# A change to a kernel

A Trainium2 kernel in raw Bass. Each change is traced through the code before it is run; then its result is given, and at the end why.

## The inputs

From the reference program:

~~~python
kernel_name = 'mk_seq_preln_d2_jaxref_r8_a732f0'
~~~

The reference program's inputs, by name, type and shape:

~~~text
L0_attn_resid_pre: float32 [2, 512, 256]
L0_attn_W_Q: float32 [16, 256, 128]
L0_attn_W_K: float32 [16, 256, 128]
L0_attn_W_V: float32 [16, 256, 128]
L0_attn_W_O: float32 [16, 128, 256]
L0_attn_b_Q: float32 [16, 128]
L0_attn_b_K: float32 [16, 128]
L0_attn_b_V: float32 [16, 128]
L0_attn_b_O: float32 [256]
L0_ffn_gate_weight: float32 [16, 256]
L0_ffn_expert_bias: float32 [16]
L0_ffn_gate_proj: float32 [16, 128, 256]
L0_ffn_up_proj: float32 [16, 128, 256]
L0_ffn_down_proj: float32 [16, 256, 128]
L0_ffn_shared_gate: float32 [128, 256]
L0_ffn_shared_up: float32 [128, 256]
L0_ffn_shared_down: float32 [256, 128]
L1_attn_q_w: float32 [256, 256]
L1_attn_k_w: float32 [256, 256]
L1_attn_v_w: float32 [256, 256]
L1_attn_q_b: float32 [256]
L1_attn_k_b: float32 [256]
L1_attn_v_b: float32 [256]
L1_attn_out_w: float32 [256, 256]
L1_attn_out_b: float32 [256]
L1_ffn_gate_w: float32 [16, 256]
L1_ffn_expert_bias: float32 [16]
L1_ffn_w_gate: float32 [16, 128, 256]
L1_ffn_w_up: float32 [16, 128, 256]
L1_ffn_w_down: float32 [16, 256, 128]
L1_ffn_sw_gate: float32 [128, 256]
L1_ffn_sw_up: float32 [128, 256]
L1_ffn_sw_down: float32 [256, 128]
~~~

## The kernel

This version passes the check below. Parts that the changes do not touch are left out, as marked.

~~~python
import itertools
from contextlib import ExitStack
import numpy as np
import concourse.bass as bass
from concourse import mybir
ALU = mybir.AluOpType
ACT = mybir.ActivationFunctionType
AX = mybir.AxisListType
F32 = mybir.dt.float32
F32R = mybir.dt.float32r
BF16 = mybir.dt.bfloat16
P = 128
B, S, D = 2, 512, 256
T = B * S
NT = T // P
QT = S // P
DC = D // P
BANK = 512
LN_EPS = 1e-5
H0, DH0 = 16, 128
N0 = B * H0
SCALE0 = float(1.0 / np.sqrt(DH0))
E, I = 16, 128
TOPK = 4
GROUPS, GROUP_KEEP = 4, 2
GSIZE = E // GROUPS
RENORM_EPS = (1e-20, 0.0)
ROUTE_SCALE = (2.5, 1.0)
BIG = 3.0e38
H1, DH1 = 16, 16
SCALE1 = float(DH1) ** -0.5
PAIRS = H1 // 2
N1 = B * PAIRS
STK = 64
ROWS_S = 3 * DH1
ROWS_M = ROWS_S + 2
PARTS = ((0, 0), (1, 0), (0, 1))
EW_SLOTS = 5
RAW_SLOTS = 3
class Tiles:
    pass
def fp(ap):
    return ap.bitcast(F32)
def build_program(nc, a, out):
    es = ExitStack()
    with es:
        sems = {}
        def sem(name):
            if name not in sems:
                sems[name] = es.enter_context(nc.semaphore(name))
            return sems[name]
        cursor = [(nc.sbuf_base + 31) // 32 * 32]
        def sb(name, shape, dt=F32):
            t = nc.alloc_sbuf_tensor_at(name, shape, dt, offset=cursor[0])
            size = int(np.prod(shape[1:])) * (2 if dt == BF16 else 4)
            cursor[0] += (size + 31) // 32 * 32
            return t
# ... lines 58 to 101 left out
        def ffn_large(r, f):
            r.ew = [sb(f"ew{f}_{p}", [P, EW_SLOTS, 3 * D], F32R) for p in ("hi", "lo")]
            r.cwb = sb(f"cwb{f}", [P, 3, S])
            r.gu = sb(f"gu{f}", [P, 2, S])
            r.guw = sb(f"guw{f}", [P, 2, S])
            r.hid_at = cursor[0]
            r.hid = [sb(f"hid{f}_{p}", [P, 2, S], F32R) for p in ("hi", "lo")]
# ... lines 109 to 133 left out
        ff = [Tiles(), Tiles()]
# ... lines 135 to 173 left out
        ps = es.enter_context(nc.psum_tensor("ps", [P, 8, BANK], F32))
        cw_dram = [nc.dram_tensor(f"cw_dram{k}", (E, T), F32).ap() for k in range(2)]
        stk_dram = [nc.dram_tensor(f"stk_{t}", (N1 * P, S), F32).ap() for t in ("q", "k")]
        def known(v):
            return isinstance(v, int)
        def wait(eng, name, value):
            if not known(value) or value > 0:
                eng.wait_ge(sem(name), value)
        def valid(n, count):
            return not known(n) or 0 <= n < count
# ... lines 184 to 197 left out
        def ln_xn(dve, k, h):
            dve.wait_ge(sem("ln_rstd"), 2 * k + h + 1)
            for t in range(h * QT, (h + 1) * QT):
                dve.tensor_scalar(xn[:, t, :], x[:, t, :], meanvar[:, t, 0:1], rstd[:, t:t + 1],
                                  ALU.subtract, ALU.mult).then_inc(sem("xn"), 1)
        RING_T = ((2, 0), (2, 1), (3, 0))
        def ln_bank(k, h, c):
            if (k, h) in RING_T:
                return BANK_OF["xT", DC * (2 * k + h) + c]
            return {(0, 0): 4, (0, 1): 0, (1, 0): 5, (1, 1): 0, (3, 1): 2}[k, h] + c
        def ln_low(dve, k, h):
            for c in range(DC):
                g = DC * h + c
                dve.wait_ge(sem("xT_hi"), 2 * DC * k + g + 1)
                dve.tensor_tensor(xT_lo[:, c, h * S:(h + 1) * S], ps[:, ln_bank(k, h, c), :],
                                  fp(xT_hi[:, c, h * S:(h + 1) * S]), ALU.subtract).then_inc(sem("xT_lo"), 1)
        def ln_pool(pool, k, halves=(0, 1)):
            if k == 0 and 0 in halves:
                pool.memset(minus_half[:, :], -0.5).then_inc(sem("half"), 1)
                pool.wait_ge(sem("half"), 1)
            for h in halves:
                pool.wait_ge(sem("ln_var"), 2 * k + h + 1)
                pool.tensor_tensor(rstd[:, h * QT:(h + 1) * QT], vareps[:, h * QT:(h + 1) * QT], minus_half[:, h * QT:(h + 1) * QT],
                                   ALU.pow).then_inc(sem("ln_rstd"), 1)
        def ln_pe(pe, k, halves=(0, 1)):
            if k == 0:
                pe.wait_ge(sem("ident"), 16)
            for h in halves:
                for c in range(DC):
                    pe.wait_ge(sem("xn"), k * NT + QT * (h + 1))
                    if (k, h) in RING_T:
                        bank_wait(pe, "xT", DC * (2 * k + h) + c)
                    for t in range(QT):
                        last = pe.transpose(ps[:, ln_bank(k, h, c), t * P:(t + 1) * P],
                                            xn[:, h * QT + t, c * P:(c + 1) * P], ident[:, :])
                    last.then_inc(sem("xT_ps"), 1)
        def ln_act(act, k, halves=(0, 1)):
            for half in halves:
                for c in range(DC):
                    act.wait_ge(sem("xT_ps"), 2 * DC * k + DC * half + c + 1)
                    act.activation(xT_hi[:, c, half * S:(half + 1) * S], ps[:, ln_bank(k, half, c), :], ACT.Copy).then_inc(sem("xT_hi"), 1)
        ROW = [slice(S - P * (qi + 1), S) for qi in range(QT)]
        QORDER = (3, 2, 0, 1)
        SPOT = {3: (4, 0), 2: (3, 0), 0: (3, 3 * P), 1: (2, 0)}
        TSPOT = {0: (7, 0), 1: (3, P), 3: (3, 0), 2: (4, 2 * P)}
        TGROUP = ((0,), (1, 3), (2,))
        def of_tile(n, qi):
            return QT * (n - 1) + QORDER.index(qi) + 1
        def of_pair(n, t):
            return 2 * (n - 1) + t + 1
        def of_group(n, g):
            return len(TGROUP) * (n - 1) + g + 1
# ... lines 250 to 380 left out
        def wv_high(act, i):
            if valid(i + 4, N0):
                n = i + 4
                wait(act, "wv_ld", 16 * (n + 1))
                wait(act, "v_ps", i + 2 - odd())
                act.activation(wv[0][:, slot_of(4), :, odd(), :], wv_raw[:, :, :], ACT.Copy).then_inc(sem("wv_hi"), 1)
        def v_rows(dve, i):
            if valid(pair_head(i), N0):
                n = pair_head(i)
                col = (n % H0 if known(n) else n - batch[0] * H0) * DH0
                wait(dve, "v_ps", halves_by(i))
                wait(dve, "pv", i - odd())
                if known(i) and i in (-2, 2):
                    dve.wait_ge(sem("bv_rows"), 1 if i < 0 else 2)
                dve.tensor_tensor(v0[:, slot_of(2 - odd()), 2 * odd():2 * odd() + 2, :],
                                  ps[:, 2, :].rearrange("p (t d) -> p t d", t=2),
                                  bv_rows[:, bass.ds(col, 2 * DH0)].unsqueeze(1).broadcast_to([P, 2, 2 * DH0]),
                                  ALU.add).then_inc(sem("v0"), 1)
# ... lines 399 to 472 left out
            def head(n):
                return n % H0 if known(n) else n - batch[0] * H0
# ... lines 475 to 496 left out
        def par(ahead):
            return (quarter[0] + ahead) % 2
        def odd():
            return quarter[0] % 2
        def slot_of(ahead):
            return (quarter[0] + ahead) // 2 % 2
        def pair_head(i):
            return i + 2 - odd()
        def halves_by(i):
            return i + 3
# ... lines 507 to 521 left out
        def a0_at_sp(sp, i):
            if i == H0:
                ffn_sp(sp, 0)
            if i == N0 - 3:
                ew_load(sp, 0, RAW_SLOTS)
        def ones_sp(sp, t, g):
            rows = stk_dram[t].rearrange("(b h r) s -> b h r s", b=B, r=STK)
            sp.wait_ge(sem("ones"), 1)
            for h in range(B):
                sp.dma_start(rows[h, g * H1 // 2:(g + 1) * H1 // 2, ROWS_S:STK, :],
                             fp(ones_r[:, :])).then_inc(sem("ones_st"), 16)
        def a0_at_pool(pool, i):
# ... lines 534 to 551 left out
            if N0 - 4 <= i <= N0 - 2:
                pool.wait_ge(sem("rden"), i + 2)
                ew_low(pool, 0, i - (N0 - 4))
            if i == N0 - 2:
                ew_low(pool, 0, 3)
            if i == N0:
                wait_f(pool, 0, "cw", 1)
                ew_low(pool, 0, 4)
                ln_pool(pool, 1, (1,))
                ew_low(pool, 0, 5)
        def warm(pe, count, bank, src):
            for _ in range(count):
                pe.matmul(ps[:, bank, :], src[:, 0:P], src[:, 0:S], start=True, stop=True)
        def bias_rows(pe, k):
            for h in range(8 * k, 8 * k + 8):
                last = pe.transpose(ps[:, BV_BANK[k] + h % 8 // 4, h % 4 * P:(h % 4 + 1) * P],
                                    bqkv0[:, 2, h:h + 1].broadcast_to([P, P]), ident[:, :])
            last.then_inc(sem("bv_ps"), 1)
        def bias_rows_act(act, k):
            act.wait_ge(sem("bv_ps"), k + 1)
            act.activation(bv_rows[:, 8 * k * DH0:8 * (k + 1) * DH0], ps[:, BV_BANK[k]:BV_BANK[k] + 2, :].rearrange("p b s -> p (b s)"),
                           ACT.Copy).then_inc(sem("bv_rows"), 1)
# ... lines 574 to 607 left out
        def a0_at_act(act, i):
            if N0 - 5 <= i < N0 and i != N0 - 2:
                ew_high_act(act, 0, i - (N0 - 5))
            if i == -3:
# ... lines 612 to 679 left out
        BV_BANK = (2, 0)
        routes = {}
        M = E + 1
        ITEMS = [(m, h) for h in range(2) for m in range(M)]
        NI = len(ITEMS)
        ROUTED = list(itertools.accumulate(int(m > 0) for m, _ in ITEMS))
        LAG3 = 9
        LOOP_AT = 4
        SPLIT_AHEAD = 2
        CWB_SLOTS = 3
        SPREAD = (3, 0)
        SPREAD_BANK = (1, 0, 1)
        GU_BANKS = ((5, 6), (4, 7))
        GU_LATE = (2, 3)
        SCORET_BANK = {(0, 0): 2, (0, 1): 1, (1, 0): 7, (1, 1): 1}
        Y_BANK = {(0, 0): (2, 3), (0, 1): (0, 1), (1, 0): (4, 7), (1, 1): (0, 1)}
        CWT_BANK = {(0, 0): 0, (0, 1): 1, (1, 0): 7, (1, 1): 3}
        GATE_UP = slice(0, 2 * D)
        DOWN = slice(2 * D, 3 * D)
        T1_AT, LOGIT_AT, ROUTE_AT, CW1_AT = ((4, 10), (5, 11), (9, 12), (14, 16))
        TANH_ITEMS = (4, 5)
        ROUTE_PARTS = (4, 3)
        PAIR_UNTIL = 20
        PER_LAYER = {"gw_ld": 16, "ebias_ld": 32, "gw_hi": 1, "gw_lo": 1, "score_ps": 2, "score_e": 2, "scoreT_ps": 2, "score_rd": 2, "cw": 2, "cwT_ps": 2, "cwT": 2,
                     "cw_st": 32, "ew_lo": NI, "gate": NI, "up": NI, "silu": NI - TANH_ITEMS[0], "gu": NI, "guw": 2 * E,
                     "hid_hi": NI, "hid_lo": NI, "y": NI}
        PER_LAYER |= {f"ew_ld{k}": 16 * len(range(k, NI, RAW_SLOTS)) for k in range(RAW_SLOTS)}
        PER_LAYER |= {f"cwb_ld{k}": 16 * len(range(k + SPREAD[0], 2 * E, CWB_SLOTS)) for k in range(CWB_SLOTS)}
        def wait_f(eng, f, name, value):
            if value > 0:
                eng.wait_ge(sem(name), value + f * PER_LAYER[name])
        def half_of(t, h):
            return t[:, h * S:(h + 1) * S]
        def ready_f(eng, f, i):
            if ITEMS[i][0] > 0:
                wait_f(eng, f, "guw", ROUTED[i])
            else:
                wait_f(eng, f, "gu", i + 1)
        def downs_at(i):
            if i < LAG3:
                return (i - 3,)
            return (i - 3, i - 2) if i == LAG3 else (i - 2,)
        def gu_pair(f, i):
            if f == 0:
                return GU_BANKS[i % 2 if i < PAIR_UNTIL else 0]
            return GU_LATE if i >= M and i % 2 else GU_BANKS[0]
        def gu_before(f, i):
            same = [p for p in range(i) if gu_pair(f, p) == gu_pair(f, i)]
            return same[-1] + 1 if same else 0
        def ew_load(sp, f, i):
            wait_f(sp, f, "ew_lo", i + 1 - RAW_SLOTS)
            sp.dma_start(ew_raw[:, i % RAW_SLOTS, :], a[f"ew{f}"][ITEMS[i][0]]).then_inc(sem(f"ew_ld{i % RAW_SLOTS}"), 16)
        def ffn_sp(sp, f):
            sp.dma_start(gw_raw[:, :, :], a[f"gw{f}"]).then_inc(sem("gw_ld"), 16)
            sp.dma_start(ebias[:, :], a[f"ebias{f}"].partition_broadcast(P)).then_inc(sem("ebias_ld"), 16)
            sp.dma_start(lower4[:, :], a["lower4"].partition_broadcast(P)).then_inc(sem("ebias_ld"), 16)
            for i in range(RAW_SLOTS):
                ew_load(sp, f, i)
        def ffn_sp_run(sp, f):
            def cwb_load(r):
                h, m = divmod(r, E)
                if r >= SPREAD[f] + CWB_SLOTS:
                    wait_f(sp, f, "guw", r + 1 - CWB_SLOTS)
                sp.dma_start(ff[f].cwb[:, r % CWB_SLOTS, :], cw_dram[f][m, h * S:(h + 1) * S].partition_broadcast(P)
                             ).then_inc(sem(f"cwb_ld{r % CWB_SLOTS}"), 16)
            def cw_store(h):
                wait_f(sp, f, "cwT", h + 1)
                sp.dma_start(half_of(cw_dram[f], h), small.cwT[:, :]).then_inc(sem("cw_st"), 16)
                wait_f(sp, f, "cw_st", 16 * (h + 1))
            for i in range(RAW_SLOTS + (f == 0), 2 * RAW_SLOTS):
                ew_load(sp, f, i)
            cw_store(0)
            for r in range(SPREAD[f], SPREAD[f] + CWB_SLOTS):
                cwb_load(r)
            for i in range(2 * RAW_SLOTS, 3 * RAW_SLOTS - 1):
                ew_load(sp, f, i)
            for i, (m, h) in enumerate(ITEMS):
                if i == CW1_AT[f]:
                    cw_store(1)
                    for r in range(E, ROUTED[i - 1] + 2):
                        cwb_load(r)
                if m > 0 and SPREAD[f] + CWB_SLOTS <= ROUTED[i] + 1 < (E if i < CW1_AT[f] else 2 * E):
                    cwb_load(ROUTED[i] + 1)
                if f == 0:
                    a1_row_sp(sp, i)
                if LOOP_AT <= i + 1 and i + SPLIT_AHEAD + RAW_SLOTS < NI:
                    ew_load(sp, f, i + SPLIT_AHEAD + RAW_SLOTS)
        def logits(pe, f, h):
            pe.wait_ge(sem("xT_lo"), DC * (2 * (2 * f + 1) + h + 1))
            if h == 0:
                wait_f(pe, f, "gw_lo", 1)
            if (f, h) == (1, 0):
                bank_wait(pe, "logits", 0)
            for j in range(3 * DC):
                c, (pw, px) = j // 3, PARTS[j % 3]
                last = pe.matmul(ps[0:E, Y_BANK[f, h][0], :], small.gw[pw][:, c, :], half_of((xT_hi, xT_lo)[px][:, c, :], h),
                                 start=j == 0, stop=j == 3 * DC - 1)
            last.then_inc(sem("score_ps"), 1)
        def score_turn(pe, f, h):
            wait_f(pe, f, "score_e", h + 1)
            if (f, h) == (1, 0):
                bank_wait(pe, "scoreT", 0)
            for t in range(QT):
                last = pe.transpose(ps[:, SCORET_BANK[f, h], t * E:(t + 1) * E], small.sexp[:, t * P:(t + 1) * P], ident[0:E, 0:E])
            last.then_inc(sem("scoreT_ps"), 1)
        def cw_turn(pe, f, h):
            wait_f(pe, f, "cw", h + 1)
            if (f, h) == (0, 0):
                pe.wait_ge(sem("x_add"), 3)
            if (f, h) == (1, 0):
                bank_wait(pe, "cwT", 0)
            for t in range(QT):
                last = pe.transpose(ps[0:E, CWT_BANK[f, h], t * P:(t + 1) * P], small.cw[:, h, t, :], ident[:, :])
            last.then_inc(sem("cwT_ps"), 1)
        def cw_spread(pe, i):
            pe.wait_ge(sem("cwT"), 1)
            pe.wait_ge(sem("x_add"), 4)
            if i == 3:
                pe.wait_ge(sem("guw"), 1)
            r = ROUTED[i] - 1
            pe.matmul(ps[:, SPREAD_BANK[r], :], ident[0:E, r:r + 1].broadcast_to([E, P]), small.cwT[:, :],
                      start=True, stop=True).then_inc(sem("cw_spread"), 1)
        def cw_weighted(dve, i):
            r = ROUTED[i] - 1
            dve.wait_ge(sem("cw_spread"), r + 1)
            dve.wait_ge(sem("gu"), i + 1)
            if i >= 2:
                dve.wait_ge(sem("hid_lo"), i - 1)
            dve.tensor_tensor(ff[0].guw[:, i % 2, :], ff[0].gu[:, i % 2, :], ps[:, SPREAD_BANK[r], :], ALU.mult).then_inc(sem("guw"), 1)
        def gate(pe, f, i):
            m, h = ITEMS[i]
            pe.wait_ge(sem("xT_lo"), DC * (2 * (2 * f + 1) + h + 1))
            wait_f(pe, f, "ew_lo", i + 1)
            silu_done(pe, f, gu_before(f, i))
            if (f, i) == (1, 0):
                pe.wait_ge(sem("max"), TILES)
            if (f, i) == (1, M):
                wait_f(pe, f, "cwT", 2)
            for j in range(3 * DC):
                c, (pw, px) = j // 3, PARTS[j % 3]
                last = pe.matmul(ps[:, gu_pair(f, i)[0], :], ff[f].ew[pw][:, i % EW_SLOTS, c * P:(c + 1) * P],
                                 half_of((xT_hi, xT_lo)[px][:, c, :], h), start=j == 0, stop=j == 3 * DC - 1)
            last.then_inc(sem("gate"), 1)
        def up(pe, f, i):
            m, h = ITEMS[i]
            wait_f(pe, f, "gu", gu_before(f, i))
            for j in range(3 * DC):
                c, (pw, px) = j // 3, PARTS[j % 3]
                last = pe.matmul(ps[:, gu_pair(f, i)[1], :], ff[f].ew[pw][:, i % EW_SLOTS, (DC + c) * P:(DC + c + 1) * P],
                                 half_of((xT_hi, xT_lo)[px][:, c, :], h), start=j == 0, stop=j == 3 * DC - 1)
            last.then_inc(sem("up"), 1)
        def down(pe, f, i):
            m, h = ITEMS[i]
            wait_f(pe, f, "hid_lo", i + 1)
            if m == 0:
                wait_f(pe, f, "score_rd", h + 1)
                wait_f(pe, f, "cwT", h + 1 if (f, h) != (0, 0) else 0)
                if (f, h) == (1, 0):
                    pe.wait_ge(sem("znT"), QUADS - 1)
            for t in range(QT):
                for j, (pw, px) in enumerate(PARTS):
                    last = pe.matmul(ps[:, Y_BANK[f, h][t // 2], t % 2 * D:(t % 2 + 1) * D], ff[f].hid[px][:, i % 2, t * P:(t + 1) * P],
                                     ff[f].ew[pw][:, i % EW_SLOTS, DOWN], start=m == 0 and t % 2 == 0 and j == 0,
                                     stop=m == M - 1 and j == 2, skip_group_check=True)
            last.then_inc(sem("y"), 1)
        def row_pe(pe, f, i):
            if (f, i) == (1, 5):
                a1_last_pv(pe)
            gate(pe, f, i)
            if i == LOGIT_AT[f] + 1:
                score_turn(pe, f, 1)
            if f == 0:
                a1_row_pe(pe, i, 0)
            if (f, i) == (0, 4):
                cw_spread(pe, 3)
            up(pe, f, i)
            if f == 0:
                a1_row_pe(pe, i, 1)
            else:
                a1_tail_pe(pe, i)
            if (f, i) == (0, T1_AT[0]):
                wait_f(pe, f, "guw", 3)
                ln_pe(pe, 1, (1,))
            if i == LOGIT_AT[f]:
                logits(pe, f, 1)
            if i == CW1_AT[f]:
                cw_turn(pe, f, 1)
            for d in downs_at(i):
                down(pe, f, d)
            if (f, i) == (1, T1_AT[1]):
                ln_pe(pe, 3, (1,))
            if (f, i) == (0, ROW_T):
                ln_pe(pe, 2, (0,))
        def ffn_pe(pe, f, start):
            for i in range(start, NI):
                row_pe(pe, f, i)
            down(pe, f, NI - 2)
            if f == 0:
                a1_row_pe(pe, NI, 0)
            down(pe, f, NI - 1)
            if f == 0:
                a1_row_pe(pe, NI, 1)
        def score_exp(act, f, h):
            wait_f(act, f, "score_ps", h + 1)
            if 2 * f + h > 0:
                act.wait_ge(sem("scoreT_ps"), 2 * f + h)
            act.activation(small.sexp[:, :], ps[0:E, Y_BANK[f, h][0], :], ACT.Exp, scale=-1.0).then_inc(sem("score_e"), 1)
        def silu_of(act, f, i):
            wait_f(act, f, "gate", i + 1)
            if i >= 2:
                ready_f(act, f, i - 2)
            if i < TANH_ITEMS[f]:
                act.activation(ff[f].gu[:, i % 2, :], ps[:, gu_pair(f, i)[0], :], ACT.Tanh, scale=0.5).then_inc(sem("tanh"), 1)
            else:
                act.activation(ff[f].gu[:, i % 2, :], ps[:, gu_pair(f, i)[0], :], ACT.Silu).then_inc(sem("silu"), 1)
        def silu_done(eng, f, n):
            if n > TANH_ITEMS[f]:
                wait_f(eng, f, "silu", n - TANH_ITEMS[f])
            elif n > 0:
                eng.wait_ge(sem("gate_half"), TANH_ITEMS[0] * f + n)
        def silu_by_tanh(dve, f, i):
            half = ff[f].gu[:, i % 2, :]
            dve.wait_ge(sem("tanh"), TANH_ITEMS[0] * f + i + 1)
            dve.scalar_tensor_tensor(out=half, in0=half, scalar=1.0, in1=ps[:, gu_pair(f, i)[0], :],
                                     op0=ALU.add, op1=ALU.mult).then_inc(sem("gate_half"), 1)
        def hid_high(act, f, i):
            ready_f(act, f, i)
            wait_f(act, f, "y", i - 1)
            act.activation(ff[f].hid[0][:, i % 2, :], ff[f].guw[:, i % 2, :], ACT.Copy).then_inc(sem("hid_hi"), 1)
        def cw_take(act, f, h):
            wait_f(act, f, "cwT_ps", h + 1)
            if 2 * f + h > 0:
                act.wait_ge(sem("cw_st"), 16 * (2 * f + h))
            act.activation(small.cwT[:, :], ps[0:E, CWT_BANK[f, h], :], ACT.Copy).then_inc(sem("cwT"), 1)
        def ew_high(eng, f, i):
            wait_f(eng, f, f"ew_ld{i % RAW_SLOTS}", 16 * (i // RAW_SLOTS + 1))
            wait_f(eng, f, "y", i + 1 - EW_SLOTS)
        def ew_high_act(act, f, i):
            ew_high(act, f, i)
            act.activation(ff[f].ew[0][:, i % EW_SLOTS, :], ew_raw[:, i % RAW_SLOTS, :], ACT.Copy).then_inc(sem("ew_hi_act"), 1)
        def row_act(act, f, i):
            if (f, i) == (1, TAIL_ZT):
                read_out(act, QUADS - 1)
            if i > LAG3:
                hid_high(act, f, i - 1)
# ... lines 925 to 933 left out
            if i <= LAG3:
                hid_high(act, f, i - 1)
            if i + SPLIT_AHEAD < NI:
                ew_high_act(act, f, i + SPLIT_AHEAD)
            if f == 0:
                a1_row_act(act, i)
            if (f, i) == (1, T1_AT[1]):
                ln_act(act, 3, (1,))
        def ffn_act(act, f, start):
            for i in range(start, NI):
                row_act(act, f, i)
            hid_high(act, f, NI - 1)
            if f == 0:
                a1_row_act(act, NI)
        def ew_low(pool, f, i):
            pool.wait_ge(sem("ew_hi_act"), f * NI + i + 1)
            pool.tensor_tensor(ff[f].ew[1][:, i % EW_SLOTS, :], ew_raw[:, i % RAW_SLOTS, :], fp(ff[f].ew[0][:, i % EW_SLOTS, :]),
                               ALU.subtract).then_inc(sem("ew_lo"), 1)
        def gw_low(pool, f):
            wait_f(pool, f, "gw_hi", 1)
            pool.tensor_tensor(small.gw[1][:, :, :], gw_raw[:, :, :], fp(small.gw[0][:, :, :]), ALU.subtract).then_inc(sem("gw_lo"), 1)
            if f == 0:
                pool.memset(small.runs[:, :, :, :].rearrange("p k t e -> p (k t e)"), 0.0).then_inc(sem("route0"), 1)
        def weighted(pool, f, i):
            if ITEMS[i][0] == 0:
                return
            r = ROUTED[i] - 1
            wait_f(pool, f, f"cwb_ld{r % CWB_SLOTS}", 16 * ((r - SPREAD[f]) // CWB_SLOTS + 1))
            wait_f(pool, f, "gu", i + 1)
            wait_f(pool, f, "hid_lo", i - 1)
            pool.tensor_tensor(ff[f].guw[:, i % 2, :], ff[f].gu[:, i % 2, :], ff[f].cwb[:, r % CWB_SLOTS, :],
                               ALU.mult).then_inc(sem("guw"), 1)
        def row_pool(pool, f, i):
            if (f, i) == (0, ROW_STATS):
                ln_pool(pool, 2, (0,))
            weighted(pool, f, i)
            if i + SPLIT_AHEAD < NI:
                ew_low(pool, f, i + SPLIT_AHEAD)
            if (f, i) == (1, T1_AT[1] - 2):
                ln_pool(pool, 3, (1,))
            if f == 0:
                a1_row_pool(pool, i)
        def ffn_pool(pool, f, start):
            for i in range(start, NI):
                row_pool(pool, f, i)
        def gw_high(dve, f):
            wait_f(dve, f, "gw_ld", 16)
            dve.tensor_copy(small.gw[0][:, :, :], gw_raw[:, :, :]).then_inc(sem("gw_hi"), 1)
        def gated(dve, f, i):
            if i < TANH_ITEMS[f]:
                silu_by_tanh(dve, f, i)
            silu_done(dve, f, i + 1)
            wait_f(dve, f, "up", i + 1)
            dst = ff[f].gu
            if ITEMS[i][0] == 0:
                wait_f(dve, f, "hid_lo", i - 1)
                dst = ff[f].guw
            if i < TANH_ITEMS[f]:
                dve.scalar_tensor_tensor(out=dst[:, i % 2, :], in0=ff[f].gu[:, i % 2, :], scalar=0.5, in1=ps[:, gu_pair(f, i)[1], :],
                                         op0=ALU.mult, op1=ALU.mult).then_inc(sem("gu"), 1)
            else:
                dve.tensor_tensor(dst[:, i % 2, :], ff[f].gu[:, i % 2, :], ps[:, gu_pair(f, i)[1], :], ALU.mult).then_inc(sem("gu"), 1)
        def hid_low(dve, f, i):
            wait_f(dve, f, "hid_hi", i + 1)
            dve.tensor_tensor(ff[f].hid[1][:, i % 2, :], ff[f].guw[:, i % 2, :], fp(ff[f].hid[0][:, i % 2, :]),
                              ALU.subtract).then_inc(sem("hid_lo"), 1)
        def y_to_x(dve, f, h):
            wait_f(dve, f, "y", M * (h + 1))
            for k in range(2):
                t = QT * h + 2 * k
                dve.tensor_tensor(x[:, t:t + 2, :], x[:, t:t + 2, :],
                                  ps[:, Y_BANK[f, h][k], :].rearrange("p (t d) -> p t d", t=2), ALU.add).then_inc(sem("x_add"), 1)
        def row_dve(dve, f, i, route):
            if i == ROW_STATS:
                y_to_x(dve, f, 0)
                if f == 0:
                    ln_stats(dve, 2, 0)
            if f == 0:
                a1_row_dve(dve, i, 0)
            if i > LAG3:
                hid_low(dve, f, i - 1)
            gated(dve, f, i)
            if (f, i) == (0, T1_AT[0]):
                ln_low(dve, 1, 1)
            if f == 1:
                a1_tail_dve(dve, i)
            if i <= LAG3:
                hid_low(dve, f, i - 1)
            if f == 0:
                a1_row_dve(dve, i, 1)
            if ROUTE_AT[f] <= i < ROUTE_AT[f] + ROUTE_PARTS[f]:
                next(route)
            if (f, i) == (1, T1_AT[1] - 1):
                ln_xn(dve, 3, 1)
            if (f, i) == (1, T1_AT[1]):
                ln_low(dve, 3, 1)
            if (f, i) == (0, ROW_T):
                ln_low(dve, 2, 0)
        def ffn_dve(dve, f, route, start):
            for i in range(start, NI):
                row_dve(dve, f, i, route)
            hid_low(dve, f, NI - 1)
            if f == 0:
                a1_row_dve(dve, NI, 0)
            y_to_x(dve, f, 1)
            if f == 0:
                a1_row_dve(dve, NI, 1)
        def ffn_route(dve, f):
            done = [1 - f]
            def then(ins):
                ins.then_inc(sem(f"route{f}"), 1)
                done[0] += 1
            def prev():
                dve.wait_ge(sem(f"route{f}"), done[0])
# ... lines 1048 to 1128 left out
        QUADS = N1 // 2
        HEADS = 4
        TILES = QUADS * HEADS * QT
        STEPS = QUADS * QT
        SLOTS = 6
        LEAD = 7
        WARM_MAX = range(26, 32)
        LOW_DVE = 4
        S_BANKS = 3
        S_BANK = (3, 0, 1)
        PV_BANK = 2
        TAKEN_AT, ZT_AT, ZC_AT = 1, 1, 2
        ZT_TAIL, ZC_TAIL = 2, 3
        ROW_STATS, ROW_T = 19, 20
        ROW_GROUP = {21: ((0, 0), (0, 1)), 22: ((1, 0), (1, 1)), 23: ((2, 0), (2, 1)), 24: ((3, 0),), 25: ((3, 1),)}
        ROW_V = {25: 0, 26: 1}
        ROW_HIGH = {22: 0, 23: 1, 24: 2, 26: 3}
        ROW_LEAD = {27: -7, 28: -6, 29: -5, 30: -4, 31: -3, 32: -2, NI: -1}
        ROW_STACK = {23: 0, 24: 1, 26: 2, 27: 3}
        ROW_LOADS = {25: (0, 4), 29: (4, SLOTS)}
        ROW_BO, ROW_ONE = 27, 8
        STEP_T1 = 3
        STEP_GROUP = {(4, 1): (4, 0), (4, 3): (4, 1), (5, 1): (5, 0), (5, 3): (5, 1), (7, 2): (6, 0), (8, 2): (6, 1),
                      (9, 3): (7, 0), (10, 3): (7, 1)}
        STEP_HIGH = {5: 4, 6: 5, 9: 6, 11: 7}
        STEP_V = {(12, 2): 2, (13, 2): 3}
        STEP_BO = 6
        STEP_Y = {19: (0, 1), 20: (2, 3)}
        STEP_LN, STEP_T0, STEP_LOGIT = 21, 24, 25
        STEP_SPLIT = {21: 0, 22: 1, 23: 2, 27: 3, 28: 4}
        STEP_ITEM = {26: 0, 27: 1, 29: 2, 30: 3, 31: 4}
        STEP_CWT = 28
        TAIL_ZT, TAIL_ZC, TAIL_Y = 5, 6, 7
        def tile_at(n):
            quad, r = divmod(n, HEADS * QT)
            return quad, r // 8 * 2 + r % 2, r % 8 // 2
        def head_rows(quad, j, count):
            pair = 2 * quad + j // 2
            return pair % SLOTS, slice(j % 2 * STK, j % 2 * STK + count)
        def has_tile(k):
            return k + LEAD < TILES // HEADS
        def taken_at(k, j):
            return (k + 3) // QT if j == TAKEN_AT and (k + 3) % QT == 0 and 0 <= k + 3 < STEPS else None
        def zT_at(k, j):
            return k // QT - 1 if j == ZT_AT and k % QT == 1 and k > QT else None
        def zc_at(k, j):
            return k // QT // 2 - 1 if j == ZC_AT and k % QT == 2 and k > QT and k // QT % 2 == 0 else None
        ROW_RING = (2, 3, 4, 7)
        STEP_RING = (4, 5, 6, 7)
        LATE_BANK = {("zT", 5): 4, ("zc", 2): 7, ("zT", 6): 7, ("logits", 0): 4, ("scoreT", 0): 7, ("cwT", 0): 7}
        def bank_order():
            order = []
            def step(k, j):
# ... lines 1182 to 1191 left out
                if (k, j) in STEP_V:
                    order.append(("v", STEP_V[k, j]))
            for i in range(ROW_T, NI + 1):
                for j in range(2):
                    if i in ROW_LEAD:
# ... lines 1197 to 1229 left out
        ORDER, BANK_OF = bank_order()
        DONE_BY = {"max": "max", "taken": "nmT", "zT": "znT", "zc": "zc", "qk": "rs", "v": "v1", "y": "y_add", "xT": "xT_lo",
                   "logits": "score_e", "scoreT": "score_rd", "cwT": "cwT"}
        def bank_wait(eng, kind, n):
            place = ORDER.index((kind, n))
            same = [entry for entry in ORDER[:place] if BANK_OF[entry] == BANK_OF[kind, n]]
            if same:
                kind, n = same[-1]
                eng.wait_ge(sem(DONE_BY[kind]), n + 1 + (2 if kind in ("logits", "scoreT", "cwT") else 0))
        ONES_AT = {4: (0, 0), 5: (0, 1), 6: (1, 0), 7: (1, 1)}
# ... lines 1240 to 1255 left out
        def load(sp, n):
            for t, dst in enumerate((qs, ks)):
                sp.dma_start(fp(dst[:, n % SLOTS, :]), stk_dram[t][n * P:(n + 1) * P, :]).then_inc(sem(f"stage_ld{n % SLOTS}"), 16)
        def maxima(sp, quad):
            sp.wait_ge(sem("nmT"), quad + 1)
            for pair in range(2):
                for part in range(2):
                    sp.dma_start(fp(qs[ROWS_S + part:P:STK, (2 * quad + pair) % SLOTS, :]),
                                 fp(nmT[part * 16 + pair * 8:part * 16 + pair * 8 + 8, quad % 2, :])
                                 ).then_inc(sem(f"nm_st{quad % 2}"), 16)
        def a1_row_sp(sp, i):
# ... lines 1267 to 1272 left out
            if i == TAB1_AT:
                for dst, name in ((cos1, "cos1"), (sin1, "sin1")):
                    sp.dma_start(dst[:, :], a[name]).then_inc(sem("tab1"), 16)
                sp.dma_start(b1[:, :, :], a["b1"]).then_inc(sem("tab1"), 16)
                sp.dma_start(bv1[:, :], a["bv1"].partition_broadcast(P)).then_inc(sem("tab1"), 16)
            if i in ROW_STACK:
                stack(sp, ROW_STACK[i])
            if i in ROW_LOADS:
                sp.wait_ge(sem("stk_st"), 16 * 3 * (2 if ROW_LOADS[i][0] == 0 else 4))
                sp.wait_ge(sem("ones_st"), 16 * 8)
                for n in range(*ROW_LOADS[i]):
                    load(sp, n)
            if i == NI - 1:
                maxima(sp, 0)
        def loads_after(sp, quad):
            sp.wait_ge(sem("st_ps"), HEADS * QT * (quad + 1))
            for n in range(2 * quad + SLOTS, 2 * quad + SLOTS + 2):
                load(sp, n)
# ... lines 1291 to 1310 left out
        def group_pe(pe, g, sw):
# ... lines 1312 to 1316 left out
            if g == 0:
                wait_f(pe, 0, "gu", PAIR_UNTIL)
            for j in range(3 * DC):
                ch, (pw, px) = j // 3, PARTS[j % 3]
# ... lines 1321 to 1323 left out
        def v_pe(pe, v):
            bank_wait(pe, "v", v)
            pe.wait_ge(sem("w1_lo"), 5)
            for t2 in range(2):
                t = 2 * v + t2
                for j in range(3 * DC):
                    ch, (pw, px) = j // 3, PARTS[j % 3]
                    last = pe.matmul(ps[:, BANK_OF["v", v], t2 * D:(t2 + 1) * D], (xT_hi, xT_lo)[px][:, ch, t * P:(t + 1) * P],
                                     w1[pw][:, 4, ch, :], start=j == 0, stop=j == 3 * DC - 1)
            last.then_inc(sem("v1_ps"), 1)
        def maximum_pe(pe, n):
            quad, j, qi = tile_at(n)
            slot, rows = head_rows(quad, j, ROWS_S)
            if n % 8 == 0:
                pe.wait_ge(sem(f"stage_ld{slot}"), 32 * ((2 * quad + j // 2) // SLOTS + 1))
            bank_wait(pe, "max", n)
            if n in WARM_MAX:
                warm(pe, 2, BANK_OF["max", n], xT_hi[:, 0, :])
            pe.matmul(ps[:, BANK_OF["max", n], :], qs[rows, slot, qi * P:(qi + 1) * P], ks[rows, slot, :],
                      start=True, stop=True).then_inc(sem("s1"), 1)
        def taken_pe(pe, quad):
            pe.wait_ge(sem("nm_lo"), quad + 1)
            bank_wait(pe, "taken", quad)
            pe.transpose(ps[0:2 * HEADS * QT, BANK_OF["taken", quad], 0:P], fp(nm_s[:, quad % 2, :]), ident[:, :]
                         ).then_inc(sem("nmT_ps"), 1)
        def zT_pe(pe, quad):
            pe.wait_ge(sem("zst"), quad + 1)
            if quad < QUADS - 1:
                bank_wait(pe, "zT", quad)
            bank = BANK_OF["zT", quad] if quad < QUADS - 1 else ZT_TAIL
            for i in range(QT):
                last = pe.transpose(ps[:, bank, i * P:(i + 1) * P], zst[:, quad % 2, i * P:(i + 1) * P], ident[:, :])
            last.then_inc(sem("zT"), 1)
        def zc_pe(pe, ch):
            pe.wait_ge(sem("znT"), 2 * ch + 2)
            if ch < B * DC - 1:
                bank_wait(pe, "zc", ch)
            bank = BANK_OF["zc", ch] if ch < B * DC - 1 else ZC_TAIL
            for i in range(QT):
                last = pe.transpose(ps[:, bank, i * P:(i + 1) * P], znT[:, i, :, :].rearrange("p a b -> p (a b)"), ident[:, :])
            last.then_inc(sem("zcT"), 1)
# ... lines 1365 to 1377 left out
        def a1_row_pe(pe, i, part):
            if part == 1:
                for g, sw in ROW_GROUP.get(i, ()):
                    group_pe(pe, g, sw)
                if i in ROW_V:
                    v_pe(pe, ROW_V[i])
            if i in ROW_LEAD:
                for j in (0, 1) if part == 0 else (2, 3):
                    slot_pe(pe, ROW_LEAD[i], j)
        def y_pe(pe, t, bank, col):
            for ch in range(DC):
                last = pe.matmul(ps[:, bank, col:col + D], zc[:, t // QT * DC + ch, t % QT * P:(t % QT + 1) * P], w1_raw[:, 5, ch, :],
                                 start=ch == 0 and col == 0, stop=ch == DC - 1, skip_group_check=True)
            last.then_inc(sem("y1"), 1)
        def pv_pe(pe, s, j):
            quad, kt = divmod(s, QT)
            if s == 0 and j == 0:
                pe.wait_ge(sem("max"), HEADS * LEAD)
            if kt == 0 and j == 0:
                pe.wait_ge(sem("vx_one"), quad // QT + 1)
                wait(pe, "zst", quad)
                pe.wait_ge(sem("v1"), quad // QT * 2 + 2)
            pe.wait_ge(sem("e1"), HEADS * s + j + 1)
            pe.matmul(ps[2 * DH1 * j:2 * DH1 * (j + 1), PV_BANK, :], vx[quad // QT][:, kt, HEADS * (quad % QT) + j, :],
                      e1[:, s % 2 * HEADS + j, :], start=kt == 0, stop=kt == QT - 1, skip_group_check=True).then_inc(sem("pv1"), 1)
        def a1_last_pv(pe):
            for j in range(HEADS):
                pv_pe(pe, STEPS - 1, j)
        def a1_tail_pe(pe, i):
            if i == TAIL_ZT:
                pe.wait_ge(sem("e1"), HEADS * STEPS)
                zT_pe(pe, QUADS - 1)
            if i == TAIL_ZC:
                zc_pe(pe, B * DC - 1)
            if i == TAIL_Y:
                pe.wait_ge(sem("zc"), B * DC)
                for t in range(QT):
                    y_pe(pe, QT + t, t // 2, t % 2 * D)
        def a1_pe(pe):
            def scores(n):
                s, j = divmod(n, HEADS)
                quad, kt = divmod(s, QT)
                slot_at, rows = head_rows(quad, j, ROWS_M)
                if kt == 0 and j == 0:
                    pe.wait_ge(sem(f"nm_st{quad % 2}"), 64 * (quad // 2 + 1))
                if n == 0:
# ... lines 1424 to 1431 left out
            for s in range(STEPS):
# ... lines 1433 to 1436 left out
                for j in range(HEADS):
# ... lines 1438 to 1442 left out
                    if (s, j) == (STEP_LOGIT + 1, 0):
                        score_turn(pe, 1, 0)
                    if item is not None and j == 0:
                        gate(pe, 1, item)
                    if item is not None and j == 2:
                        up(pe, 1, item)
                for n, t in enumerate(STEP_Y.get(s, ())):
# ... lines 1450 to 1462 left out
        def high(act, g):
            t, mt, h = GROUPS1[g]
            act.wait_ge(sem("rr"), g + 1)
            if g == 4:
                act.wait_ge(sem("stk_st"), 16 * 3 * 4)
            act.activation(qk1[0][:, t, mt, :], rr[:, g % 2, :], ACT.Copy).then_inc(sem("qk1_hi"), 1)
        def take(act, quad):
            act.wait_ge(sem("nmT_ps"), quad + 1)
            wait(act, f"nm_st{quad % 2}", 64 * (quad // 2))
            act.activation(nmT[:, quad % 2, :], ps[0:2 * HEADS * QT, BANK_OF["taken", quad], 0:P], ACT.Copy).then_inc(sem("nmT"), 1)
        def chunk(act, ch):
            act.wait_ge(sem("zcT"), ch + 1)
            act.activation(zc[:, ch, :], ps[:, BANK_OF["zc", ch] if ch < B * DC - 1 else ZC_TAIL, :], ACT.Copy).then_inc(sem("zc"), 1)
        def read_out(act, quad):
            act.wait_ge(sem("pv1"), HEADS * QT * (quad + 1))
            wait(act, "zT", quad - 1)
            act.activation(zst[:, quad % 2, :], ps[:, PV_BANK, :], ACT.Copy).then_inc(sem("zst"), 1)
        def w1_high(act, part):
            act.wait_ge(sem(f"w1_ld{part // 2}"), 32)
            act.activation(w1[0][:, part, :, :], w1_raw[:, part, :, :], ACT.Copy).then_inc(sem("w1_hi"), 1)
        def w1_low(dve, part):
            dve.wait_ge(sem("w1_hi"), part + 1)
            dve.tensor_tensor(w1[1][:, part, :, :], w1_raw[:, part, :, :], fp(w1[0][:, part, :, :]),
                              ALU.subtract).then_inc(sem("w1_lo"), 1)
        def a1_row_act(act, i):
            if i in W1_AT:
                w1_high(act, W1_AT[i])
            if i == ROW_T:
                ln_act(act, 2, (0,))
            if i in ROW_HIGH:
                high(act, ROW_HIGH[i])
            if i in ROW_LEAD and taken_at(ROW_LEAD[i], TAKEN_AT) is not None:
                take(act, taken_at(ROW_LEAD[i], TAKEN_AT))
        def a1_tail_act(act, i):
            if i == TAIL_ZC:
                chunk(act, B * DC - 1)
        def a1_act(act):
            for s in range(STEPS):
                for j in range(HEADS):
# ... lines 1502 to 1504 left out
                    act.activation(e1[:, s % 2 * HEADS + j, :], ps[:, S_BANK[n % S_BANKS], :], ACT.Exp, scale=SCALE1).then_inc(sem("e1"), 1)
                    if j == 1 and s % QT == 0 and s > 0:
                        read_out(act, s // QT - 1)
                if taken_at(s, TAKEN_AT) is not None:
# ... lines 1509 to 1535 left out
        def low(eng, g):
            t, mt, h = GROUPS1[g]
            eng.wait_ge(sem("qk1_hi"), g + 1)
            eng.tensor_tensor(qk1[1][:, t, mt, :], rr[:, g % 2, :], fp(qk1[0][:, t, mt, :]),
                              ALU.subtract).then_inc(sem("qk1_lo_dve" if g < LOW_DVE else "qk1_lo_pool"), 1)
        def rotated(pool, g):
            pool.wait_ge(sem("rs"), 2 * (g + 1))
            wait(pool, "qk1_hi", g - 1)
            if g - 2 < LOW_DVE:
                wait(pool, "qk1_lo_dve", g - 1)
            else:
                wait(pool, "qk1_lo_pool", g - 1 - LOW_DVE)
            pool.tensor_tensor(rr[:, g % 2, :], rc[:, g % 2, :], rs[:, g % 2, :], ALU.add).then_inc(sem("rr"), 1)
        def x_bias(pool, h):
            pool.wait_ge(sem("xn"), 2 * NT + QT * (h + 1))
            pool.tensor_tensor(x[:, h * QT:(h + 1) * QT, :], x[:, h * QT:(h + 1) * QT, :],
                               bo_row[:, 1, :].unsqueeze(1).broadcast_to([P, QT, D]), ALU.add).then_inc(sem("x_bo"), 1)
        def a1_row_pool(pool, i):
            if i == ROW_ONE:
                for h in range(B):
                    if h == 0:
                        pool.memset(vx[h][:, :, :, DH1:2 * DH1], 1.0).then_inc(sem("vx_one"), 1)
            if i in ROW_GROUP and ROW_GROUP[i][-1][1] == 1:
                rotated(pool, ROW_GROUP[i][-1][0])
            if i == ROW_BO:
                x_bias(pool, 0)
        def a1_pool(pool):
            ln_pool(pool, 2, (1,))
            ln_xn(pool, 2, 1)
            pool.memset(vx[1][:, :, :, DH1:2 * DH1], 1.0).then_inc(sem("vx_one"), 1)
            for g in range(4, 8):
                rotated(pool, g)
                low(pool, g)
                if g == 5:
                    x_bias(pool, 1)
            ln_pool(pool, 3, (0,))
            ln_xn(pool, 3, 0)
            gw_low(pool, 1)
            for i in range(3):
                ew_low(pool, 1, i)
            for i in range(3, 5):
                ew_low(pool, 1, i)
            for i in range(1, 5):
                weighted(pool, 1, i)
                if i in (2, 4):
                    ew_low(pool, 1, 4 + i // 2)
        def group_dve(dve, g, sw):
            t, mt, h = GROUPS1[g]
            dst, table = ((rc, cos1), (rs, sin1))[sw]
            dve.wait_ge(sem("qk1_ps"), 2 * g + sw + 1)
            wait(dve, "rr", g - 1)
            if (g, sw) == (0, 0):
                dve.wait_ge(sem("tab1"), 16 * 4)
            dve.scalar_tensor_tensor(out=dst[:, g % 2, :], in0=ps[:, BANK_OF["qk", 2 * g + sw], :],
                                     scalar=b1[:, 2 * t + sw, mt:mt + 1], in1=table[:, :],
                                     op0=ALU.add, op1=ALU.mult).then_inc(sem("rs"), 1)
        def v_dve(dve, v):
            dve.wait_ge(sem("v1_ps"), v + 1)
            dve.tensor_tensor(vx[v // 2][:, v % 2 * 2:v % 2 * 2 + 2, :, 0:DH1],
                              ps[:, BANK_OF["v", v], :].rearrange("p (t h d) -> p t h d", t=2, h=H1),
                              bv1[:, :].rearrange("p (h d) -> p h d", h=H1).unsqueeze(1).broadcast_to([P, 2, H1, DH1]),
                              ALU.add).then_inc(sem("v1"), 1)
        def maximum_dve(dve, n):
# ... lines 1599 to 1603 left out
            if n % (HEADS * QT) == HEADS * QT - 1:
# ... lines 1605 to 1608 left out
                dve.tensor_tensor(nm_s[:, quad % 2, 16:32], nm1[:, quad % 2, :], fp(nm_s[:, quad % 2, 0:16]),
                                  ALU.subtract).then_inc(sem("nm_lo"), 1)
        def normal(dve, quad):
            zt = ps[:, BANK_OF["zT", quad] if quad < QUADS - 1 else ZT_TAIL, :].rearrange("p (i j d) -> p i j d", i=QT, j=HEADS)
            dve.wait_ge(sem("zT"), quad + 1)
            dve.reciprocal(rd[:, :, :], zt[:, :, :, DH1]).then_inc(sem("rd"), 1)
            dve.wait_ge(sem("rd"), quad + 1)
            wait(dve, "zcT", quad // 2)
            dve.tensor_tensor(znT[:, :, quad % 2, :].rearrange("p i (j d) -> p i j d", j=HEADS), zt[:, :, :, 0:DH1],
                              rd[:, :, :].unsqueeze(3).broadcast_to([P, QT, HEADS, DH1]), ALU.mult).then_inc(sem("znT"), 1)
        def slot_dve(dve, k, j):
            if has_tile(k):
                maximum_dve(dve, HEADS * (k + LEAD) + j)
            if zT_at(k, j) is not None:
                normal(dve, zT_at(k, j))
            if (k, j) in STEP_GROUP:
                group_dve(dve, *STEP_GROUP[k, j])
            if (k, j) in STEP_V:
                v_dve(dve, STEP_V[k, j])
        def a1_row_dve(dve, i, part):
            if part == 0 and i == ROW_T:
                ln_xn(dve, 2, 0)
            if part == 1:
# ... lines 1632 to 1642 left out
        def a1_tail_dve(dve, i):
            if i == TAIL_ZT:
                normal(dve, QUADS - 1)
            if i == TAIL_Y + 1:
                ln_stats(dve, 3, 1)
            if i == TAIL_Y:
                for k in range(2):
                    t = QT + 2 * k
                    dve.wait_ge(sem("x_bo"), B)
                    dve.wait_ge(sem("y1"), t + 2)
                    dve.tensor_tensor(x[:, t:t + 2, :], x[:, t:t + 2, :],
                                      ps[:, k, :].rearrange("p (t d) -> p t d", t=2), ALU.add).then_inc(sem("x_add"), 1)
        def a1_dve(dve):
            def y_add(t, bank):
                dve.wait_ge(sem("y1"), t + 1)
                dve.tensor_tensor(x[:, t, :], x[:, t, :], ps[:, bank, 0:D], ALU.add).then_inc(sem("y_add"), 1)
                if t % 2 == 1:
                    dve.wait_ge(sem("y_add"), t + 1)
                    dve.sem_inc(sem("x_add"), 1)
# ... lines 1662 to 1693 left out
        def _(sp):
            def x_load(h):
                sp.dma_start(x[:, h * QT:(h + 1) * QT, :], a["x"].rearrange("(t p) d -> p t d", p=P)[:, h * QT:(h + 1) * QT, :]
                             ).then_inc(sem(f"x_ld{h}"), 16)
# ... lines 1698 to 1701 left out
            for k in range(2):
                sp.dma_start(bo_in[:, k, :], a[f"bo{k}"]).then_inc(sem("tab0"), 16)
            for dst, name in ((cos0, "cos0"), (sin0, "sin0")):
                sp.dma_start(dst[:, :], a[name]).then_inc(sem("tab0"), 16)
            sp.dma_start(bqkv0[:, :, :], a["bqkv0"]).then_inc(sem("tab0"), 16)
            a0_steps(sp, a0_sp, a0_at_sp, -3)
# ... lines 1708 to 1732 left out
        def _(act):
            a0_steps(act, a0_act, a0_at_act)
            ffn_act(act, 0, LOOP_AT)
            a1_act(act)
            ffn_act(act, 1, LOOP_AT + 1)
        @block.vector
        def _(dve):
            dve.memset(ones_r[:, :].bitcast(F32), 1.0).then_inc(sem("ones"), 1)
            ln_stats(dve, 0, 0)
            ln_xn(dve, 0, 0)
            ln_low(dve, 0, 0)
            a0_steps(dve, a0_dve, a0_at_dve)
            ffn_dve(dve, 0, routes[0], LOOP_AT)
            a1_dve(dve)
            ffn_dve(dve, 1, routes[1], LOOP_AT + 1)
        @block.gpsimd
        def _(pool):
            ln_pool(pool, 0, (0,))
            a0_steps(pool, a0_pool, a0_at_pool)
            ffn_pool(pool, 0, LOOP_AT)
            a1_pool(pool)
            ffn_pool(pool, 1, LOOP_AT + 1)
def _rope_tables():
    pos = np.arange(S, dtype=np.float32)
    inv0 = (1.0 / np.float32(10000.0) ** (np.arange(0, DH0, 2, dtype=np.float32) / np.float32(DH0))).astype(np.float32)
    f0 = (pos[None, :] * inv0[:, None]).astype(np.float32)
    cos0, sin0 = np.repeat(np.cos(f0), 2, 0), np.repeat(np.sin(f0), 2, 0)
    sin0[0::2] *= -1.0
    inv1 = (1.0 / np.float32(10000.0) ** (np.arange(0, DH1, 2, dtype=np.float32) / np.float32(DH1))).astype(np.float32)
    f1 = (pos[None, :] * inv1[:, None]).astype(np.float32)
    cos1 = np.tile(np.concatenate([np.cos(f1), np.cos(f1)]), (P // DH1, 1))
    sin1 = np.tile(np.concatenate([-np.sin(f1), np.sin(f1)]), (P // DH1, 1))
    return cos0, sin0, cos1, sin1
def _layout(i):
    def chunks(m):
        return m.reshape(-1, P, m.shape[-1]).transpose(1, 0, 2)
# ... lines 1769 to 1771 left out
    def heads(wt):
        return wt.reshape(H0, DC, P, DH0).transpose(0, 2, 1, 3)
# ... lines 1774 to 1777 left out
    d["bqkv0"] = np.tile(bias.transpose(2, 0, 1), (1, 1, B))
# ... lines 1779 to 1798 left out
def kernel(**inputs):
    import concourse.bacc as bacc
    from concourse.bass_utils import run_bass_kernel_spmd
    nc = bacc.Bacc("TRN2", target_bir_lowering=False, num_devices=1)
    arrays = {f"in_{k}": v for k, v in _layout(inputs).items()}
    aps = {k[3:]: nc.dram_tensor(k, v.shape, mybir.dt.from_np(v.dtype), kind="ExternalInput").ap() for k, v in arrays.items()}
    out = nc.dram_tensor("out", (T, D), F32, kind="ExternalOutput").ap()
    build_program(nc, aps, out)
    r = run_bass_kernel_spmd(nc, [arrays], core_ids=[0])
    return r.results[0]["out"].reshape(B, S, D)
~~~

## The check

Each version is built for the chip and then run in the instruction-level simulator with its race detector on. The run must end, and the outputs must be finite and agree with the reference within bounds. A version can fail by a data race, a semaphore race, a deadlock, NaN or inf, wrong values, a read of memory that it has not written, or a refusal by the build. The simulator fills memory that was never written with NaN and refuses most reads of bytes that still belong to an earlier tile.

## Change 1, to the kernel above

~~~diff
--- before.py
+++ after.py
@@ -711,7 +711,7 @@
         def half_of(t, h):
             return t[:, h * S:(h + 1) * S]
         def ready_f(eng, f, i):
-            if ITEMS[i][0] > 0:
+            if ITEMS[i][0] > 0 and i < TANH_ITEMS[f]:
                 wait_f(eng, f, "guw", ROUTED[i])
             else:
                 wait_f(eng, f, "gu", i + 1)
@@ -841,6 +841,8 @@
                     last = pe.matmul(ps[:, Y_BANK[f, h][t // 2], t % 2 * D:(t % 2 + 1) * D], ff[f].hid[px][:, i % 2, t * P:(t + 1) * P],
                                      ff[f].ew[pw][:, i % EW_SLOTS, DOWN], start=m == 0 and t % 2 == 0 and j == 0,
                                      stop=m == M - 1 and j == 2, skip_group_check=True)
+                if (f, i, t) == (1, NI - 1, 1):
+                    last.then_inc(sem("y_half"), 1)
             last.then_inc(sem("y"), 1)
         def row_pe(pe, f, i):
             if (f, i) == (1, 5):
@@ -959,9 +961,14 @@
                 return
             r = ROUTED[i] - 1
             wait_f(pool, f, f"cwb_ld{r % CWB_SLOTS}", 16 * ((r - SPREAD[f]) // CWB_SLOTS + 1))
-            wait_f(pool, f, "gu", i + 1)
-            wait_f(pool, f, "hid_lo", i - 1)
-            pool.tensor_tensor(ff[f].guw[:, i % 2, :], ff[f].gu[:, i % 2, :], ff[f].cwb[:, r % CWB_SLOTS, :],
+            dst = ff[f].gu
+            if i < TANH_ITEMS[f]:
+                wait_f(pool, f, "gu", i + 1)
+                wait_f(pool, f, "hid_lo", i - 1)
+                dst = ff[f].guw
+            else:
+                silu_done(pool, f, i + 1)
+            pool.tensor_tensor(dst[:, i % 2, :], ff[f].gu[:, i % 2, :], ff[f].cwb[:, r % CWB_SLOTS, :],
                                ALU.mult).then_inc(sem("guw"), 1)
         def row_pool(pool, f, i):
             if (f, i) == (0, ROW_STATS):
@@ -985,9 +992,11 @@
             silu_done(dve, f, i + 1)
             wait_f(dve, f, "up", i + 1)
             dst = ff[f].gu
-            if ITEMS[i][0] == 0:
+            if ITEMS[i][0] == 0 or i >= TANH_ITEMS[f]:
                 wait_f(dve, f, "hid_lo", i - 1)
                 dst = ff[f].guw
+            if ITEMS[i][0] > 0 and i >= TANH_ITEMS[f]:
+                wait_f(dve, f, "guw", ROUTED[i])
             if i < TANH_ITEMS[f]:
                 dve.scalar_tensor_tensor(out=dst[:, i % 2, :], in0=ff[f].gu[:, i % 2, :], scalar=0.5, in1=ps[:, gu_pair(f, i)[1], :],
                                          op0=ALU.mult, op1=ALU.mult).then_inc(sem("gu"), 1)
@@ -998,9 +1007,12 @@
             dve.tensor_tensor(ff[f].hid[1][:, i % 2, :], ff[f].guw[:, i % 2, :], fp(ff[f].hid[0][:, i % 2, :]),
                               ALU.subtract).then_inc(sem("hid_lo"), 1)
         def y_to_x(dve, f, h):
-            wait_f(dve, f, "y", M * (h + 1))
             for k in range(2):
                 t = QT * h + 2 * k
+                if (f, h, k) == (1, 1, 0):
+                    dve.wait_ge(sem("y_half"), 1)
+                else:
+                    wait_f(dve, f, "y", M * (h + 1))
                 dve.tensor_tensor(x[:, t:t + 2, :], x[:, t:t + 2, :],
                                   ps[:, Y_BANK[f, h][k], :].rearrange("p (t d) -> p t d", t=2), ALU.add).then_inc(sem("x_add"), 1)
         def row_dve(dve, f, i, route):
@@ -1568,12 +1580,12 @@
                 low(pool, g)
                 if g == 5:
                     x_bias(pool, 1)
+            ew_low(pool, 1, 0)
             ln_pool(pool, 3, (0,))
             ln_xn(pool, 3, 0)
             gw_low(pool, 1)
-            for i in range(3):
-                ew_low(pool, 1, i)
-            for i in range(3, 5):
+            pool.wait_ge(sem("nm_lo"), QUADS)
+            for i in range(1, 5):
                 ew_low(pool, 1, i)
             for i in range(1, 5):
                 weighted(pool, 1, i)
~~~

### Trace

1. The hunks, in order.
- `ready_f`: for routed items with i >= `TANH_ITEMS[f]` it now waits on `gu` i+1 instead of `guw`. Its users are `silu_of` and `hid_high`.
- `down`: adds semaphore `y_half`, on the t=1 matmul of (f=1, item 33).
- `weighted`: from `TANH_ITEMS[f]` on, the product goes in place into `gu[i%2]` after `silu_done`. The waits on `gu` and `hid_lo` go.
- `gated`: from `TANH_ITEMS[f]` on, it writes `guw[i%2]` after `hid_lo` i-1 and, for routed items, after `guw` ROUTED[i].
- `y_to_x`: (1,1,0) waits on `y_half`.
- `a1_pool`: `ew_low(1,0)` moves ahead of `ln_pool(3,(0,))`, and a wait on `nm_lo` 8 precedes items 1 to 4.

2. Numbers. M=17, NI=34. ITEMS[0]=(0,0), ITEMS[17]=(0,1). ROUTED[3]=3, ROUTED[4]=4, ROUTED[33]=32. `TANH_ITEMS` is (4,5) and `SPREAD` is (3,0). In layer 0, items 1 to 3 are weighted on the vector engine by `cw_weighted`, and Pool weights from item 4. Both increment `guw`.

3. Data path at a middle item, f=0, i=10, slot 0. `silu_of` writes `gu[0]` after `ready_f(8)`, which is `gu` >= 9, given once `gated(8)` has read `gu[0]`. Pool waits `silu_done(11)` = `silu` >= 7 (items 4 to 10 are seven) and multiplies in place. `gated(10)` waits `guw` >= ROUTED[10] = 10 and reads `gu[0]`. The chain is closed by `wait_f(dve, f, "guw", ROUTED[i])`. Is `guw[0]` free for it? `hid_lo` >= 9 covers item 8, and `hid_low(8)` itself follows `hid_hi`. At i=10 the call that makes `hid_lo` 9, `hid_low(dve, f, 8)` in row 9, precedes `gated`, so the engine does not wait on itself ahead of program order.

4. Last item, i=33, slot 1: `silu` >= 30, which is PER_LAYER 34-4; `guw` >= 32 = 2*E. Item 17 skips Pool and the new `guw` wait and still writes `guw`. In layer 1 the first new item is 5: `silu` >= 1+30, `guw` >= 5+32. Pool also made `guw` increments 1 to 4 there, so the changeover stays on one engine.

5. `cwb` slots: `cwb_load(r)` waits `guw` r-2, and Pool's increment still belongs to the instruction that reads `cwb`, so the slot is not freed early. Both in-place operands are SBUF fp32, legal on Pool.

6. Changeover in layer 0, items 3 to 4. Who orders Pool's increment for item 4 after the vector engine's for item 3? Before, Pool waited `gu` >= 5, made by `gated(4)`. `cw_weighted(3)` must precede `gated(4)` on the vector queue: `hid_low(3)` and `ln_low(1,1)` both follow from `guw` 3, the printed `row_dve` has nothing between `gated(4)` and them, and part 0 of `a1_row_dve` does nothing at row 4. So the old wait supplied the order. That wait is now gone for i=4.

7. What does Pool wait for now at item 4?
- `silu` >= 1. `silu_of(4)` waits `gate` 5 and `ready_f(2)` = `guw` >= 2. `gate(4)` waits `silu_done(3)` = `gate_half` 3 and `ew_lo` 5. None needs `guw` 3. On ACT, `hid_high(3)` follows at row 4, because i <= LAG3 puts it at the end of the row, after the left-out lines that must hold the silu.
- `cwb_ld0` >= 16. r=3 is below SPREAD+CWB_SLOTS=6, so that load waits no `guw`, only `cw_store(0)` and hence `cwT` 1.
- Earlier Pool work: `wait_f(pool, 0, "cw", 1)`, `ew_low` 4, `ln_pool(1,(1,))`, `ew_low` 5. `ew_low` 5 needs `y` >= 1 through `ew_high`, item 0 only. `ln_pool` needs `ln_var` 4, whose place among the vector engine's left-out a0 lines is unseen.

8. Timing of the other side: `cw_spread(pe, 3)` is issued in row 4 after `gate(4)`, and `cw_weighted(3)` waits `cw_spread` 3 and `gu` 4. So the third vector increment and Pool's item 4 both become possible after `gate(4)`, along separate paths.

9. Consequence: with `guw` at 2, Pool's item 4 can raise it to 3 first. `hid_high(3)` waits `guw` >= 3 by `ready_f` (3 < 4), `silu_of(5)` uses the same value to overwrite `gu[1]`, and PE waits `guw` >= 3 before `ln_pe(1,(1,))` reuses spread banks. Each can be met by an increment that says nothing of `cw_weighted(3)`.

10. Could `gated(4)` hang? It wants `guw` >= 4, and its own engine has issued three increments before it, plus Pool's one. The sum reaches 4, so no cycle here. Rows 21, 22, 23 and 25 put `rotated` on Pool between weighted items; their vector partners are partly left out and are not judged.

11. `y_half`: at (1,33), t=1 ends bank `Y_BANK[1,1][0]` = 0, and t=2,3 write bank 1. The Trainium skill says matmuls complete in program order, so bank 0 is final; the vector read of bank 0 runs beside writes to bank 1, no collision. k=1 still waits `y` 34. The increment at t=1 and the `y` increment at t=3 sit on different matmuls.

12. `a1_pool`: `ew_low(1,0)` waits `ew_hi_act` 35, which ACT makes at step 21, not depending on layer norm 3. `nm_lo` reaches 8 with the last maximum tile, at step 24 (k+7 < 32). Item 0's `gate` at step 26 has `ew_lo` from the early call; items 1 to 4 come from step 27 on. `ew_load(3)` waits `ew_lo` 1, satisfied. No cycle.

13. Forecast: the steady state, the tail and the layer-1 reordering hold. The fault is at layer 0's changeover, where two engines increment `guw` without the order that `gu` >= 5 gave, so the `guw` >= 3 waits can be met by different increments. The one reservation is the unseen place of `ln_var` 4, which could order Pool after item 3. A semaphore race is the likelier result; any data race on `guw[1]` or `gu[1]` follows from it.

Verdict before the run: it fails with a semaphore race (chance of passing: 32 in 100).

### Result

The version failed with a semaphore race.

~~~text
SemaphoreRace: Pool (I-12523) increments semaphore 126:guw from 3 to 4 and is not ordered after PE (I-3277)'s wait for it >= 3, which can be met by DVE (I-10808) (incremented it to 3) and also by this update: on hardware the wait may pass after either.
~~~

## Trying a fix

Steps 6 and 9 found it: Pool's update from 3 to 4 is `weighted` for item 4, and PE's wait is `wait_f(pe, f, "guw", 3)`. Restoring `gu` 5 would deadlock against `gated(4)`, so Pool must wait for `guw` 3 instead.

~~~diff
--- before.py
+++ after.py
@@ -969,4 +969,6 @@
             else:
                 silu_done(pool, f, i + 1)
+            if r == SPREAD[f]:
+                wait_f(pool, f, "guw", r)
             pool.tensor_tensor(dst[:, i % 2, :], ff[f].gu[:, i % 2, :], ff[f].cwb[:, r % CWB_SLOTS, :],
                                ALU.mult).then_inc(sem("guw"), 1)
~~~

In layer 0 the new wait acts at r=3, when only the vector engine's three increments exist, so Pool's fourth follows all that PE counted. In layer 1 the value is 0 and nothing is emitted. `cw_weighted(3)` needs `cw_spread` 3, `gu` 4 and `hid_lo` 2, none from Pool's item 4, so no cycle should form. What remains is a hidden race over left-out tile placement, above all under the earlier `ew_low(pool, 1, 0)`. Chance of passing: 77 in 100.

The patched version passed the check.

The run confirms that waiting for `guw` 3 at item 4 removes the reported race and adds no deadlock; the patched version was not run on a chip. It cures the fault and keeps every hunk. It gives up Pool's freedom to weight item 4 before `cw_weighted(3)` ends. The sentence "Pool must wait for `guw` 3" before the run is too strong: leaving item 4 of layer 0 on the old path, in `ready_f`, `weighted` and `gated`, would also restore the order. The pass does not prove the `y_half` and `a1_pool` hunks singly.

## Why change 1 failed

For a wait for at least a count, an increment that it did not count is safe when ordered after the wait, or after the increments that it counted. Before the change the second held: Pool's item 4 waited for `gated(4)`, which follows `cw_weighted(3)` on the vector queue. `silu_done(pool, f, i + 1)` gives no such order.

A chip could be harmed (not run), unless the `xn` increments that `ln_pe(pe, 1, (1,))` also waits for, whose place is left out, come after `cw_weighted(3)`: PE passing early writes transposes into banks 0 and 1, as `ln_bank(1, 1, c)` gives, while `cw_weighted(3)` may still read bank 1, `SPREAD_BANK[2]`. The Trainium skill's PSUM page says such a collision raises an error and returns wrong data to readers.

The trace in hindsight. The forecast was right. Step 7 decided it, by listing what Pool's item 4 still waits for, and step 9 named the very PE wait in the message.

Two steps behind the verdict leaned on left-out lines: step 6, for where `cw_weighted(3)` is called, and step 7, for the place of `ln_var` 4. The result settles the second doubt: no unseen line orders Pool's increment. The patched version keeps the `y_half` and `a1_pool` edits, which agrees with steps 11 and 12. Step 9 also named `hid_high(3)` and `silu_of(5)`; the added wait orders Pool's increment for those two waits as well.

To carry over. When a wait on one engine is dropped because its data path moved, check whether it also ordered increments of a semaphore that two engines share, at the item where counting passes from one engine to the other.
